# A change to a kernel

A Trainium2 kernel in raw Bass. Each change is traced through the code before it is run; then its result is given, and at the end why.

## The inputs

From the reference program:

~~~python
kernel_name = 'mk_cond_resid_d4_seqx_r4_1e3813'
~~~

The reference program's inputs, by name, type and shape:

~~~text
x: float32 [16, 256, 256]
cond_1024: float32 [16, 256]
L0_cond_Wx: float32 [256, 256]
L0_cond_Wh: float32 [256, 256]
L0_cond_b: float32 [256]
L1_cond_Wx: float32 [256, 1024]
L1_cond_Wh: float32 [256, 1024]
L1_cond_b: float32 [1024]
L2_cond_gate_w: float32 [768, 4]
L2_cond_gate_b: float32 [4]
L2_cond_time_w: float32 [256, 8]
L2_cond_time_b: float32 [8]
L2_cond_ew1: float32 [4, 256, 1024]
L2_cond_eb1: float32 [4, 1024]
L2_cond_ew2: float32 [4, 1024, 256]
L2_cond_eb2: float32 [4, 256]
L2_cond_sw1: float32 [256, 1024]
L2_cond_sb1: float32 [1024]
L2_cond_sw2: float32 [1024, 256]
L2_cond_sb2: float32 [256]
L3_cond_base_up: float32 [256, 256]
L3_cond_base_down: float32 [256, 256]
L3_cond_ln_gamma: float32 [256]
L3_cond_ln_beta: float32 [256]
L3_cond_W1: float32 [256, 256]
L3_cond_bias1: float32 [256]
L3_cond_W2: float32 [256, 8192]
L3_cond_bias2: float32 [8192]
~~~

## The kernel

This version passes the check below. Parts that the changes do not touch are left out, as marked.

~~~python
from contextlib import ExitStack
import concourse.bass as bass
import numpy as np
from concourse import mybir
F32 = mybir.dt.float32
F16 = mybir.dt.float16
I32 = mybir.dt.int32
ALU = mybir.AluOpType
ACT = mybir.ActivationFunctionType
AX_X = mybir.AxisListType.X
P = 128
B, T, D = 16, 256, 256
C = D // P
U = 16
NB = T // U
G = 8
H = 4
E = 4
SHARED = E
F = 1024
M = F // P
# ... lines 22 to 35 left out
def build_program(nc, a, out, scratch):
    ctx = ExitStack()
    with ctx:
# ... lines 39 to 44 left out
        WE = sb("WE", [P, 2 * (E + 1), 2, C * F], F16)
# ... lines 46 to 50 left out
        stage = [sb(f"stage{i}", [P, 2048], F32) for i in range(2)]
# ... lines 52 to 69 left out
        to = sb("to", [P, C * B], F32)
# ... lines 71 to 77 left out
        blocksum = sb("blocksum", [P, C * B, NB], F32)
# ... lines 79 to 99 left out
        cond = sb("cond", [B, D], F32)
        sq, ln = gel[0:B, 0, :], gel[0:B, 1, :]
        st = sb("st", [B, 4], F32)
        lnwb = GH[0:B].rearrange("b i h n -> b (i h n)").bitcast(F32)
        gamma, beta = lnwb[:, 0:D], lnwb[:, D:2 * D]
        lnT = sb("lnT", [P, C, B], F32)
        bias1 = sb("bias1", [P, C], F32)
        hidT = sb("hidT", [P, C, 2, B], F32)
        low_f = sb("low_f", [P, LOW_N], F32)
        low_bias = sb("low_bias", [P, LOW_N], F32)
        rows = sb("rows", [P, 2, Q * C, R, LOW_D], F16)
        bank = [ctx.enter_context(nc.psum_tensor(f"bank{i}", [P, 512], F32)) for i in range(8)]
        FIG, OB = bank[0:2], bank[2:4]
        RB, HB, YB = bank[4], bank[5:7], bank[7]
        low_bank = HB[0][:, 256:256 + LOW_N]
        x_bank = [bank[0:4], [*bank[5:8], bank[1]]]
        mid_bank = [bank[0:2], bank[6:8]]
        place = [0]
        def late(*shape):
            n = int(np.prod(shape))
            place[0] += n
            flat = seq[:, 2 * (place[0] - n):2 * place[0]].bitcast(F32)
            names = ["i", "j", "k", "l"][:len(shape)]
            return flat.rearrange(f"p ({' '.join(names)}) -> p {' '.join(names)}", **dict(zip(names, shape)))
        lg, pr, rank, w_be = [late(E, B) for _ in range(4)]
        g1, g2 = late(B), late(B)
        before = late(E, E, B)
        oh, oh_s = late(2, E, B), late(2, E, B)
        wmask = late(E, 3, B)
        wprod = late(2, E, 3, B)
        wslot = late(2, 3, B)
        tmp_bm, b1sel = late(2, B, M), late(2, B, M)
        tmp_y = late(C, 3 * B)
        ybias = late(C, 3, B)
        idx_f = late(2, B)
        xhl_flat = XHL[:].rearrange("p h c b t -> p (h c b t)")
        xin = xhl_flat.bitcast(F32).rearrange("p (s b d) -> p s b d", s=2, b=B)
        w2_in = stage[1].rearrange("p (c n) -> p c n", c=C)
        dead = stage[0]
        down, up, upT = [dead[:, i * C * D:(i + 1) * C * D].rearrange("p (c n) -> p c n", c=C) for i in range(3)]
        low = [stage[1][0:K3, 512 * i:512 * (i + 1)].bitcast(F16) for i in range(4)]
        adead = WE[:].rearrange("p j h n -> p (j h n)")
        X3 = seq[:, 2 * place[0]:2 * place[0] + 4096].rearrange("p (s h c t) -> p s h c t", s=4, h=2, c=C)
        MH = adead[:, 6144:8192].rearrange("p (s h c t) -> p s h c t", s=2, h=2, c=C)
        fdead = adead[:, 8192:16384].bitcast(F32)
        weff_f = fdead[:, 0:2048].rearrange("p (s q c n) -> p s q c n", s=2, q=2, c=C)
        beside = 2 * place[0] + 4096
        assert beside + 3072 <= 12288
        weff_home = {(0, 0): seq[:, beside:beside + 1024], (1, 0): seq[:, beside + 1024:beside + 2048],
                     (0, 1): seq[:, beside + 2048:beside + 3072], (1, 1): adead[:, 0:1024]}
        weff = {at: home.rearrange("p (h c n) -> p h c n", h=2, c=C) for at, home in weff_home.items()}
        early_f = dead[:, 3 * C * D:4 * C * D].rearrange("p (c n) -> p c n", c=C)
        EARLY = ((0, 0), (0, 1), (1, 0))
        EARLY_PAIR = B // 2 - 2
        mid = fdead[:, 2048:3072].rearrange("p (s c t) -> p s c t", s=2, c=C)
        y4 = fdead[:, 3072:4096].rearrange("p (s k d) -> p s k d", s=2, k=2)
        names = """ld_stage0 ld_stage1 ld_small ld_first ld_cond ld_bias ld_rnn
            ld_x0 ld_x1 ld_x2 ld_x3 ld_x4 ld_x5 ld_x6 ld_x7
            ld_updown ld_low0 ld_low1 ld_low2 ld_low3 st_scratch st_out0 st_out1
            a_whi v_wlo g_const v_const pe_x a_x v_x
            pe_cond v_cond a_cond v_gate pe_gate a_gate v_xr v_x2p v_sum
            a_xr p_xr pe_rx pe_r a_rh  p_rlo p_x1 p_x1h p_x1l
            ld_gate_bias p_gate_bias a_fig_seed a_o_seed pe_fig pe_o a_fig v_ig v_c2 a_tc v_hh v_h2 v_hl v_x2
            pe_h a_g v_gh v_gl pe_d v_y
            pe_mod v_seg v_oh v_wm v_idx v_ln a_ln v_own p_b1 p_bias pe_w2 v_low a_low v_lowlo ld_bias2
            pe_ad v_ad v_x3 pe_e0 pe_e1 v_e0 v_e1 a_e0 a_e1 v_w0 v_w1 a_x3 p_x3
            pe_id pe_mid a_mid v_mid pe_out a_out""".split()
        s = {n: sem(n) for n in names}
        block = ctx.enter_context(nc.Block())
        PIECE = 256
        N_RNN, N_LSTM, N_MATRIX = 1, 16, 8
        LSTM_SPLIT = N_RNN + N_LSTM
        SHARED_SPLIT = LSTM_SPLIT + 2 * N_MATRIX
        ALL_SPLIT = SHARED_SPLIT + 2 * E * N_MATRIX
        def rnn_piece():
            flat = lambda t: t.rearrange("p w c n -> p (w c n)")
            return flat(rnn_raw), S_RNN, flat(RW[:, HI]), flat(RW[:, LO])
        def lstm_piece(i):
            w, c, gate = i // 8, i // 4 % 2, i % 4
            scale = (S_LSTM, S_LSTM / 2)[w] * (2 if gate == 3 else 1)
            at = slice(gate * D, (gate + 1) * D)
            return (stage[w][:, (i % 8) * PIECE:(i % 8 + 1) * PIECE], scale, LW[:, HI, w, c, at], LW[:, LO, w, c, at])
        def shared_piece(i):
            w, at = i // N_MATRIX, slice(i % N_MATRIX * PIECE, (i % N_MATRIX + 1) * PIECE)
            j = 2 * SHARED + w
            return stage[w][:, at], (S_W1, S_W2)[w], WE[:, j, HI, at], WE[:, j, LO, at]
        def expert_piece(j, i):
            at = slice(i * PIECE, (i + 1) * PIECE)
            part_ = lambda h: WE[:, bass.ds(j, 1), h, at].rearrange("p o n -> p (o n)")
            return stage[0][:, at], S_W1, part_(HI), part_(LO)
        EXPERT_WINDOWS = (2, 4, 5, 6, 7, 9, 11, 12)
        def x_tiles(half, i):
            return X[:, i % C, 4 * (i // C):4 * (i // C) + 4, half * P:(half + 1) * P]
        def in_slot(b, slot):
            return b * 8 + (16 - 8 * slot)
        def in_quarter(b, r):
            return b * 4 + (16 - 4 * r)
        cols = lambda name, k: a[name].rearrange("(m p) -> p m", p=P)
        def small_tables(engine):
            small = [(sb1[:, :], cols("L2_cond_sb1", M)), (sb2[:, :], cols("L2_cond_sb2", C)),
                     (gate_w[:, :, :], a["L2_cond_gate_w"].rearrange("(f p) e -> p f e", p=P)),
                     (time_w[:, :, :], a["L2_cond_time_w"].rearrange("(c p) e -> p c e", p=P)),
                     (gate_b[:, :], a["L2_cond_gate_b"].rearrange("(e o) -> e o", o=1)),
                     (time_b[:, :], a["L2_cond_time_b"].rearrange("(k e) -> e k", k=2)),
                     ]
            small += [(eb1[:, e, :], a["L2_cond_eb1"][e].rearrange("(m p) -> p m", p=P)) for e in range(E)]
            small += [(eb2[:, e, :], a["L2_cond_eb2"][e].rearrange("(m p) -> p m", p=P)) for e in range(E)]
            assert len(small) == N_SMALL
            for dst, src in small:
                engine.dma_start(dst, src).then_inc(s["ld_small"], 16)
        def adapter_steps(engine, step):
            first, turns = 3, 2
            for b in range(first):
                step(b, b, b > 0, True, True, True)
            for i in range(turns):
                for k in range(4):
                    step(i * 4 + (first + k), (first + k) % 4, True, True, True, True)
            for b in range(first + 4 * turns, B + 1):
                step(b, b % 4, True, b < B, b + 1 < B, b + 2 < B)
        @block.sync
        def _(sp):
            with nc.allow_non_contiguous_dma(reason="small tables, once"):
                sp.dma_start(cond[:, :], a["cond_1024"]).then_inc(s["ld_cond"], 16)
                wide = lambda w: w.rearrange("(c p) n -> p c n", p=P)
                def load_x(half, quarter):
                    some = slice(4 * quarter, 4 * quarter + 4)
                    sp.dma_start(xin[:, half, some, :], a["x"][some, half * P:(half + 1) * P, :].rearrange("b t d -> t b d")
                                 ).then_inc(s[f"ld_x{half * 4 + quarter}"], 16)
                for quarter in range(4):
                    load_x(0, quarter)
                for w, name in enumerate(("L0_cond_Wx", "L0_cond_Wh")):
                    sp.dma_start(rnn_raw[:, w], wide(a[name])).then_inc(s["ld_rnn"], 16)
                sp.wait_ge(s["g_const"], 3)
                for row in (0, 32):
                    sp.dma_start(bias_rows[row:row + 1, 0:4 * D],
                                 a["L1_cond_b"].rearrange("(a n) -> a n", a=1)).then_inc(s["ld_bias"], 16)
                    sp.dma_start(bias_rows[row:row + 1, 4 * D:5 * D],
                                 a["L0_cond_b"].rearrange("(a n) -> a n", a=1)).then_inc(s["ld_bias"], 16)
                for w, name in enumerate(("L1_cond_Wx", "L1_cond_Wh")):
                    sp.dma_start(stage[w][:, :].rearrange("p (c n) -> p c n", c=C), wide(a[name])
                                 ).then_inc(s[f"ld_stage{w}"], 16)
                for quarter in range(4):
                    load_x(1, quarter)
                for i, tile in enumerate(FIG_TILES + O_TILES):
                    sp.dma_start(gate_bias[:, i:i + 1], a["L1_cond_b"][tile * P:(tile + 1) * P].rearrange("(p o) -> p o", o=1)
                                 ).then_inc(s["ld_gate_bias"], 16)
                small_tables(sp)
                sp.wait_ge(s["v_wlo"], N_RNN + N_LSTM // 2)
                sp.dma_start(stage[0][:, :].rearrange("p (c n) -> p c n", c=C), wide(a["L2_cond_sw1"])
                             ).then_inc(s["ld_stage0"], 16)
# ... lines 250 to 276 stand in the diff
                sp.wait_ge(s["a_low"], Q * C)
                sp.wait_ge(s["v_lowlo"], Q * C)
                for g in range(Q * C):
                    for place, h in enumerate((HI, LO, HI) if g // C in LEFT else (HI, HI, LO)):
                        for t in range(4):
                            at = g % C * P + t * LOW_D
                            dst = scratch[place, :, g // C, at:at + LOW_D].rearrange("(b r) d -> b r d", r=R)
                            sp.dma_start(dst, rows[32 * t:32 * t + B, h, g]).then_inc(s["st_scratch"], 16)
                sp.wait_ge(s["st_scratch"], N_SCRATCH)
            def load_low(b, r):
                sp.dma_start(low[r], scratch[:, bass.ds(b * R, R), :, :].rearrange("h r q d -> h r (q d)")
                             ).then_inc(s[f"ld_low{r}"], 16)
            def store_out(b, slot):
                sp.wait_ge(s["a_out"], b * 2 + 2)
                sp.dma_start(out[bass.ds(b, 1), :, :].rearrange("o (k p) d -> p (o k) d", p=P),
                             y4[:, slot]).then_inc(s[f"st_out{slot}"], 16)
            def step(b, r, prev, this, next1, next2):
                if not isinstance(b, int) or b + 4 < B:
                    sp.wait_ge(s["pe_e1"], b + 1)
                    load_low(b + 4, r)
                if prev:
                    store_out(b - 1, (r + 1) % 2)
            for b in range(4):
                load_low(b, b)
            adapter_steps(sp, step)
            for slot in range(2):
                sp.wait_ge(s[f"st_out{slot}"], 16 * (B // 2))
        @block.gpsimd
        def _(pool):
            nc.gpsimd.memset(idf[:], 0.0).then_inc(s["g_const"], 1)
            nc.gpsimd.memset(id64[:], 0.0).then_inc(s["g_const"], 1)
            nc.gpsimd.memset(bias_rows[:], 0.0).then_inc(s["g_const"], 1)
            pool.wait_ge(s["g_const"], 3)
            for ident, one in ((idf, 1.0), (id64, S_AD)):
                nc.gpsimd.affine_select(out=ident[:], in_=ident[:], compare_op=ALU.not_equal, fill=one,
                                        base=0, pattern=[[-1, P]], channel_multiplier=1
                                        ).then_inc(s["g_const"], 1)
            def rnn_step(blk, r):
                n = blk * U + r
                slot = r % 2
                x = X[:, :, :, bass.ds(blk * U + r, 1)].rearrange("p c b o -> p (c b o)")
                h = rf[:, slot].rearrange("p c b -> p (c b)")
                x1 = x1s[:, slot].rearrange("p c b -> p (c b)")
                pool.wait_ge(s["a_rh"], n + 1)
                nc.gpsimd.tensor_tensor(RH[:, slot, LO], rf[:, slot], RH[:, slot, HI], ALU.subtract
                                        ).then_inc(s["p_rlo"], 1)
                nc.gpsimd.tensor_tensor(x1, x, h, ALU.add).then_inc(s["p_x1"], 1)
                xs = XS[:, (r // G) % 2]
                nc.gpsimd.tensor_tensor(xs[:, HI, :, r % G, :],
                                        X[:, :, :, bass.ds(blk * U + r, 1)].rearrange("p c b o -> p c (b o)"),
                                        rf[:, slot], ALU.add).then_inc(s["p_x1h"], 1)
                pool.wait_ge(s["p_x1"], 2 * n + 1)
                pool.wait_ge(s["p_x1h"], n + 1)
                nc.gpsimd.tensor_tensor(xs[:, LO, :, r % G, :], x1s[:, slot], xs[:, HI, :, r % G, :],
# ... lines 331 to 340 left out
            for part_, scale in ((slice(0, 4), S_LSTM), (slice(4, 6), 2 * S_LSTM), (slice(6, 8), S_LSTM)):
                nc.gpsimd.tensor_scalar(gate_bias[:, part_], gate_bias[:, part_], scale, None, ALU.mult
                                        ).then_inc(s["p_gate_bias"], 1)
            for it in range(NB - 1):
# ... lines 345 to 372 left out
            pool.wait_ge(s["v_y"], NB + 1)
# ... lines 374 to 389 left out
        def _(act):
            act.sem_inc(s["a_g"], M)
            with nc.allow_non_contiguous_dma(reason="small tables, once"):
                for dst, src in ((gamma[:, :], a["L3_cond_ln_gamma"].partition_broadcast(B)),
                                 (beta[:, :], a["L3_cond_ln_beta"].partition_broadcast(B)),
                                 (bias1[:, :], cols("L3_cond_bias1", C)),
                                 (AW1[:, :, :], a["L3_cond_W1"].rearrange("(c p) n -> p c n", p=P))):
                    act.dma_start(dst, src).then_inc(s["ld_first"], 16)
# ... lines 398 to 411 left out
            act.wait_ge(s["ld_rnn"], 32)
            weight_hi(rnn_piece())
            for m in range(C):
                if m == 0:
                    act.wait_ge(s["pe_cond"], 3)
                    act.wait_ge(s["ld_first"], 16 * N_FIRST)
# ... lines 418 to 452 left out
                                         [P, tiles.stop - tiles.start, steps * B]), ACT.Copy).then_inc(s[done], 1)
            def seeds(it, u, last):
                if u % H == H - 1 and not (last and u >= U - 2 * H):
                    seed(it * U + u + 1, FIG[u // H % 2], slice(0, 6), H, "a_fig_seed")
                if u % G == G - 1 and not last:
                    seed(it * U + u + 1, OB[u // G], slice(6, 8), G, "a_o_seed")
            def x_hi(blk, c):
                act.wait_ge(s["pe_rx"], blk)
                nc.scalar.activation(XR[:, HI, c], X[:, c, :, blk * U:(blk + 1) * U].rearrange("p b t -> p t b"),
                                     ACT.Copy).then_inc(s["a_xr"], 1)
            def gelu(tile, m, scale, bias, banks):
                act.wait_ge(s["pe_h"], tile + 1)
                act.wait_ge(s["v_gl"], tile - 1)
                nc.scalar.activation(gel[:, m % 2, :], banks[m % len(banks)][:, 0:256], ACT.Gelu_apprx_tanh,
                                     scale=scale, bias=bias).then_inc(s["a_g"], 1)
            def shared_gelu(tile, m):
                act.wait_ge(s["pe_h"], tile + 1)
                act.wait_ge(s["v_gl"], tile - 1)
                nc.scalar.activation(gel[:, m % 2, :], HB[m % 2][:, 0:256], ACT.Gelu_apprx_tanh,
                                     scale=1 / S_W1, bias=sb1[:, m:m + 1])
                act.wait_ge(s["pe_d"], tile - 3)
                nc.scalar.activation(GH[:, m % 4, HI], HB[m % 2][:, 0:256], ACT.Gelu_apprx_tanh,
                                     scale=1 / S_W1, bias=sb1[:, m:m + 1]).then_inc(s["a_g"], 1)
            piece = 0
            for r in range(U):
                rnn_step(0, r)
                if r in X_HI_FIRST:
                    x_hi(1, X_HI_FIRST.index(r))
                for _ in range(LSTM_PIECES[r]):
                    if piece % 8 == 0:
                        act.wait_ge(s[f"ld_stage{piece // 8}"], 16)
                    weight_hi(lstm_piece(piece))
                    piece += 1
            def block_steps(it, first, last, matrix=False):
                for u in range(U):
                    lstm_gates(it, u)
                    if not last:
                        rnn_step(it + 1, u)
                    lstm_cell(it, u)
                    seeds(it, u, last)
                    if not first:
                        for kind, m in FILL[u]:
                            if kind == "h":
                                shared_gelu(it * M + m, m)
                    if it < NB - 2 and u in X_HI:
                        x_hi(it + 2, X_HI.index(u))
                    for i in SHARED_PIECES[u] if first else ():
                        if i % N_MATRIX == 0:
                            act.wait_ge(s[f"ld_stage{i // N_MATRIX}"], 32)
                        if i == 0:
                            act.wait_ge(s["v_const"], 6)
                        weight_hi(shared_piece(i))
                    if matrix and u == HI_WINDOW:
# ... lines 506 to 513 stand in the diff
                nc.scalar.activation(rows[:, HI, bass.ds(g, 1)].rearrange("p o r d -> p d (o r)"),
                                     low_f[:].rearrange("p (d r) -> p d r", r=R), ACT.Copy, scale=S_LOW
                                     ).then_inc(s["a_low"], 1)
            block_steps(0, True, False)
            for it in range(1, 2 * E + 1):
                block_steps(it, False, False, matrix=True)
            for it in range(2 * E + 1, NB - 1):
                block_steps(it, False, False)
            block_steps(NB - 1, False, True)
            for m in range(M):
                shared_gelu(NB * M + m, m)
                if m == 1:
                    act.wait_ge(s["v_gate"], 3)
                    nc.scalar.activation(pr, lg, ACT.Exp).then_inc(s["a_gate"], 1)
                    nc.scalar.preload_act_table_set(GELU_TANH_SET)
            act.wait_ge(s["p_b1"], 2 * E - 1)
            def x3_hi(b, slot):
                if not isinstance(b, int) or b >= 4:
                    act.wait_ge(s["pe_id"], b - 3)
                nc.scalar.activation(X3[:, slot, HI], X[:, :, bass.ds(b, 1), :].rearrange("p c o t -> p c (o t)"),
                                     ACT.Copy).then_inc(s["a_x3"], 1)
            def weff_hi(n, b, slot, first):
                act.wait_ge(s[f"v_e{n}"], b + 1)
                if not first:
                    act.wait_ge(s[("pe_mid", "pe_out")[n]], b * 2 - 2)
                src = early_f if (n, b) in EARLY else weff_f[:, slot, n]
                nc.scalar.activation(weff[slot, n][:, HI], src, ACT.Copy).then_inc(s[f"a_e{n}"], 1)
            def routed_pair(i):
                for n in range(4 * M):
                    j = n % (2 * M)
                    slot, m = j // M, j % M
                    gelu((NB + 1) * M + i * (4 * M) + n, j, 1 / S_W1,
                         b1sel[:, slot, bass.ds(i * 2 + n // (2 * M), 1), m:m + 1].rearrange("p a b -> p (a b)"),
                         bank[0:4])
                    if i == EARLY_PAIR and n in (12, 20, 28):
                        e = EARLY[n // 8 - 1]
                        weff_hi(*e, e[1], True)
            for i in range(B // 2 - 1):
                routed_pair(i)
            act.wait_ge(s["v_x3"], 6 + 6 * 2)
            for b in range(2):
                x3_hi(b, b)
            routed_pair(B // 2 - 1)
            nc.scalar.preload_act_table_set(GELU_SET)
            def step(b, r, prev, this, next1, next2):
                slot = r % 2
                if next2:
                    x3_hi(b + 2, (r + 2) % 4)
                if this:
                    for m in range(C):
                        act.wait_ge(s["pe_mid"], b * 2 + m + 1)
                        if m == 0 and (not isinstance(b, int) or b >= 2):
                            act.wait_ge(s["v_mid"], b * 2 - 2)
                        nc.scalar.activation(mid[:, slot, m, :], mid_bank[slot][m][:, 0:256], ACT.Gelu,
# ... lines 568 to 581 left out
        def _(dve):
# ... lines 583 to 593 left out
            def weight_lo(n, piece):
                view, scale, hi, lo = piece
                dve.wait_ge(s["a_whi"], n + 1)
                V.scalar_tensor_tensor(lo, view, scale, hi, ALU.mult, ALU.subtract).then_inc(s["v_wlo"], 1)
# ... lines 598 to 605 left out
            dve.wait_ge(s["ld_cond"], 16)
# ... lines 607 to 626 left out
            dve.wait_ge(s["ld_first"], 16 * N_FIRST)
# ... lines 628 to 633 left out
            dve.wait_ge(s["ld_bias"], 64)
# ... lines 635 to 646 left out
            def split_x2(blk, piece):
                at = bass.ds(blk * U, U)
                if piece == 0:
                    dve.wait_ge(s["v_x2"], blk * U + U)
                    V.tensor_copy(xhl[:, HI, :, at], xcb[:, :, at]).then_inc(s["v_x2p"], 1)
                elif piece == 1:
                    dve.wait_ge(s["v_x2p"], blk * 2 + 1)
                    V.tensor_tensor(xhl[:, LO, :, at], xcb[:, :, at], xhl[:, HI, :, at], ALU.subtract
                                    ).then_inc(s["v_x2p"], 1)
                else:
                    half = slice((piece - 2) * B, (piece - 1) * B)
                    V.reduce_sum(blocksum[:, half, bass.ds(blk, 1)], xcb[:, half, at], AX_X).then_inc(s["v_sum"], 1)
            def split_last(part_):
                lo, hi_, at = ((0, 12, 0), (12, U, 2))[part_]
                t = slice((NB - 1) * U + lo, (NB - 1) * U + hi_)
                dve.wait_ge(s["v_x2"], (NB - 1) * U + hi_)
                V.tensor_copy(xhl[:, HI, :, t], xcb[:, :, t]).then_inc(s["v_x2p"], 1)
                dve.wait_ge(s["v_x2p"], (NB - 1) * 2 + at + 1)
                V.tensor_tensor(xhl[:, LO, :, t], xcb[:, :, t], xhl[:, HI, :, t], ALU.subtract
                                ).then_inc(s["v_x2p"], 1)
            def add_y(blk):
                dve.wait_ge(s["pe_d"], blk * M + 2 * M)
                at = bass.ds(blk * U, U)
                V.scalar_tensor_tensor(xcb[:, :, at], YB[:, :].rearrange("p (a t) -> p a t", t=U), 1 / S_W2,
                                       xcb[:, :, at], ALU.mult, ALU.add).then_inc(s["v_y"], 1)
# ... lines 672 to 675 left out
            def split_g(tile, m):
# ... lines 677 to 679 left out
                dve.wait_ge(s["v_gh"], tile + 1 - (NB + 1) * M)
# ... lines 681 to 728 left out
            def cut_sums(h):
                if h == HI:
                    dve.wait_ge(s["v_x2p"], 2 * (NB - 1))
                for k, (lo, hi_) in enumerate(spans):
                    free(V.reduce_sum(part[:, h, k, :], xhl[:, h, :, lo:hi_], AX_X))
            def seg_sums():
                dve.wait_ge(s["v_sum"], 2 * (NB - 1))
                for seg, (lo, hi_) in enumerate(((0, cut[0]), (cut[0] + 1, cut[1]), (cut[1] + 1, NB - 1))):
# ... lines 737 to 770 left out
            def add_bias(g):
                dve.wait_ge(s["pe_w2"], g + 1)
                dve.wait_ge(s["ld_bias2"], g * 64 + 64)
                V.tensor_tensor(low_f[:], low_bank, low_bias[:], ALU.add).then_inc(s["v_low"], 1)
# ... lines 775 to 779 left out
            def block_steps(it, first, last, xr, matrix=False):
                for u in range(U):
# ... lines 782 to 791 left out
                    for i in SHARED_PIECES[u] if first else ():
                        weight_lo(LSTM_SPLIT + i, shared_piece(i))
# ... lines 794 to 797 left out
                    if matrix and u in EXPERT_WINDOWS:
                        i = EXPERT_WINDOWS.index(u)
                        weight_lo((it - 1) * N_MATRIX + (SHARED_SPLIT + i), expert_piece(it - 1, i))
# ... lines 801 to 807 left out
            dve.wait_ge(s["ld_small"], 16 * N_SMALL)
            for it in range(1, 2 * E + 1):
                block_steps(it, False, False, True, matrix=True)
            for it in range(2 * E + 1, NB - 2):
                block_steps(it, False, False, True)
            block_steps(NB - 2, False, False, False)
            block_steps(NB - 1, False, True, False)
            split_last(1)
            for k in (2, 3):
                split_x2(NB - 1, k)
# ... lines 818 to 829 left out
            def split_next():
                m = next(tail_tile)
                shared_lo(NB * M + m, m)
# ... lines 833 to 838 left out
            ahead = pr.rearrange("p (j o) b -> p j o b", o=1).to_broadcast([P, E, E, B])
            ours = pr.rearrange("p (o e) b -> p o e b", o=1).to_broadcast([P, E, E, B])
            link(V.tensor_tensor(before, ahead, ours, ALU.is_gt))
# ... lines 842 to 859 left out
            add_y(NB - 1)
# ... lines 861 to 890 left out
            def routed_split(i, n):
                split_g((NB + 1) * M + i * (4 * M) + n, n)
            def routed_out(b, k, seg):
                lo, hi_ = SEGMENTS[seg]
                if seg == 0:
                    dve.wait_ge(s["pe_d"], (NB + 1) * M + b * (2 * M) + (k + 1) * M)
# ... lines 897 to 911 left out
            def weff_lo(n, b, slot):
                dve.wait_ge(s[f"a_e{n}"], b + 1)
                src = early_f if (n, b) in EARLY else weff_f[:, slot, n]
                V.tensor_tensor(weff[slot, n][:, LO], src, weff[slot, n][:, HI], ALU.subtract
                                ).then_inc(s[f"v_w{n}"], 1)
            def early_matrix(n):
                k, stage_ = divmod(n - 8, 8)
# ... lines 919 to 974 left out
        def _(pe):
# ... lines 976 to 983 left out
            pe.wait_ge(s["ld_cond"], 16)
# ... lines 985 to 1010 left out
            pe.wait_ge(s["ld_first"], 16 * N_FIRST)
# ... lines 1012 to 1028 left out
                                     lambda h: XR[:, h, c].rearrange("p t b -> p (t b)"), False)
                last.then_inc(s["pe_rx"], 1)
            def rnn_step(blk, r):
                n = blk * U + r
                old = (r + 1) % 2
                z = RB[:, :].rearrange("p (m t b) -> p m t b", m=C, t=U)
                if not isinstance(n, int) or n > 0:
                    pe.wait_ge(s["a_rh"], n)
                for m in range(C):
                    for c in range(C):
                        for h in (HI, LO):
                            MM(z[:, m, r], RW[:, h, 1, c, m * P:(m + 1) * P], RH[:, old, HI, c],
                               start=False, stop=False, skip_group_check=True)
                if not isinstance(n, int) or n > 0:
                    pe.wait_ge(s["p_rlo"], n)
                for m in range(C):
                    for c in range(C):
                        last = MM(z[:, m, r], RW[:, HI, 1, c, m * P:(m + 1) * P], RH[:, old, LO, c],
                                  start=False, stop=(c == C - 1), skip_group_check=True)
                last.then_inc(s["pe_r"], 1)
            def lstm_step(blk, u):
                n = blk * U + u
                old = (u + 1) % 2
                def tile_at(bank_, steps, i, tile):
                    at = i * steps * B + u % steps * B
                    return bank_[:, at:at + B], tile
                fig = [tile_at(FIG[u // H % 2], H, i, tile) for i, tile in enumerate(FIG_TILES)]
                o = [tile_at(OB[u // G], G, i, tile) for i, tile in enumerate(O_TILES)]
                if not isinstance(n, int) or n > 0:
                    pe.wait_ge(s["v_hh"], n)
                for gates, done in ((fig, "pe_fig"), (o, "pe_o")):
                    for z, tile in gates:
                        for c in range(C):
                            for h in (HI, LO):
                                MM(z, LW[:, h, 1, c, tile * P:(tile + 1) * P], LH[:, old, HI, c],
                                   start=False, stop=False, skip_group_check=True)
                    if gates is fig and (not isinstance(n, int) or n > 0):
                        pe.wait_ge(s["v_hl"], n)
                    for z, tile in gates:
                        for c in range(C):
                            last = MM(z, LW[:, HI, 1, c, tile * P:(tile + 1) * P], LH[:, old, LO, c],
                                      start=False, stop=(c == C - 1), skip_group_check=True)
                    last.then_inc(s[done], 1)
            def hidden(tile, w, x, bank_, free):
                free()
                for c in range(C):
                    last = three(bank_[:, 0:256], lambda h: w(h, c), lambda h: x(h, c), c == 0, c == C - 1)
                last.then_inc(s["pe_h"], 1)
            def down_(tile, j, w, first, last_, ybank):
                pe.wait_ge(s["v_gl"], tile + 1)
                for c in range(C):
                    last = three(ybank[:, c * 256:(c + 1) * 256], lambda h: w(h, c),
                                 lambda h: GH[:, j % 4, h], first and c == 0, last_)
                last.then_inc(s["pe_d"], 1)
# ... lines 1083 to 1088 stand in the diff
                hidden(tile, lambda h, c: SW1[:, h, c, m * P:(m + 1) * P],
                       lambda h, c: XHL[:, h, c, :, bass.ds(blk * U, U)], HB[m % 2], free)
# ... lines 1091 to 1101 stand in the diff
                              w2_in[:, c, t * LOW_N:(t + 1) * LOW_N], start=(c == 0), stop=(c == C - 1),
                              skip_group_check=True)
                if c == C - 1:
                    last.then_inc(s["pe_w2"], 1)
            def lstm_x(bank_, i, tile, group, steps, fresh):
                n = (steps.stop - steps.start) * B
                z = bank_[:, i * n:(i + 1) * n]
                if fresh:
                    MM(z, bias_pad[:, tile * P:(tile + 1) * P], ones_pad[:, 0:n], start=(i == 0), stop=False,
                       skip_group_check=True)
                for c in range(C):
                    three(z, lambda h: LW[:, h, 0, c, tile * P:(tile + 1) * P],
                          lambda h: XS[:, group, h, c, steps].rearrange("p t b -> p (t b)"), False)
            def fig_x(turn, i):
                part_ = turn % (U // H)
                if i == 0 and turn >= 2:
                    pe.wait_ge(s["a_fig_seed"], turn - 1)
                lstm_x(FIG[part_ % 2], i, FIG_TILES[i], part_ * H // G, slice(part_ * H % G, part_ * H % G + H),
                       turn < 2)
            def o_x(turn, i):
                if i == 0 and turn >= 2:
                    pe.wait_ge(s["a_o_seed"], turn - 1)
                lstm_x(OB[turn % 2], i, O_TILES[i], turn % 2, slice(0, G), turn < 2)
            pe.wait_ge(s["v_wlo"], N_RNN)
            pe.wait_ge(s["v_const"], 5)
            pe.wait_ge(s["v_cond"], 3)
            pe.wait_ge(s["a_cond"], 2)
            rnn_x(0)
            for r in range(U):
                rnn_step(0, r)
                if r in X_STEPS:
                    transpose_x(1, r - X_STEPS[0])
                if r >= FIG_STEP:
                    if r == FIG_STEP:
                        pe.wait_ge(s["p_x1l"], H)
                        pe.wait_ge(s["v_wlo"], N_RNN + N_LSTM // 2)
                        pe.wait_ge(s["v_const"], 6)
                    fig_x(0, r - FIG_STEP)
            pe.wait_ge(s["a_rh"], U)
            rnn_x(1)
            pe.wait_ge(s["p_x1l"], U)
            for i in range(C):
                o_x(0, i)
            pe.wait_ge(s["v_wlo"], LSTM_SPLIT)
            pe.wait_ge(s["v_x"], 12)
            def modulation():
                pe.wait_ge(s["v_seg"], 1)
                pe.wait_ge(s["a_rh"], T)
                for k in range(2):
                    for c in range(C):
                        last = MM(RB[0:E, (1 + k) * B:(2 + k) * B], time_w[:, c, k * E:(k + 1) * E],
                                  silu[:, c * B:(c + 1) * B], start=(k == c == 0), stop=(c == C - 1),
                                  skip_group_check=True)
                last.then_inc(s["pe_mod"], 1)
            def logits():
                pe.wait_ge(s["v_gate"], 1)
                pe.wait_ge(s["v_seg"], 2)
                for f in range(6):
                    MM(RB[0:E, 0:B], gate_w[:, f, :], gate_in[:, f // 2, (f % 2) * B:(f % 2 + 1) * B],
                       start=False, stop=False, skip_group_check=True)
            def last_logits():
                pe.wait_ge(s["v_sum"], 2 * NB)
                for c in range(C):
                    last = MM(RB[0:E, 0:B], gate_last[:, c, :], blocksum[:, c * B:(c + 1) * B, NB - 1],
                              start=False, stop=(c == C - 1), skip_group_check=True)
                last.then_inc(s["pe_gate"], 1)
            def spread_logits():
                pe.wait_ge(s["v_gate"], 2)
                MM(RB[:, P:P + E * B], ones_e[:, :], lg_diag[:].rearrange("p e b -> p (e b)"), start=True, stop=True,
                   skip_group_check=True).then_inc(s["pe_gate"], 1)
            def block_steps(it, first, last, rx, matrix=False):
                for u in range(U):
                    lstm_step(it, u)
                    if not last:
                        rnn_step(it + 1, u)
                    elif u == 7:
                        modulation()
                    elif u == 11:
                        logits()
                    if u == 0:
                        pe.wait_ge(s["p_x1l"], it * U + U)
                    part_ = (u // H + 1) % (U // H)
                    if part_ > 0 or not last:
                        if u == U - H:
                            pe.wait_ge(s["p_x1l"], it * U + (U + G))
                        for i in ((0, 1), (2,), (3, 4), (5,))[u % H]:
                            fig_x(it * (U // H) + u // H + 1, i)
                    if u == 0:
                        for i in range(C):
                            o_x(2 * it + 1, i)
                    if u == U - 1 and not last:
                        for i in range(C):
                            o_x(2 * it + 2, i)
                    if not first:
                        for kind, m in FILL[u]:
                            if kind == "h":
                                shared_hidden(it - 1, m)
                            else:
                                shared_down(it - 1, m)
                    if matrix:
                        if u in LOW_WINDOWS:
                            done = [m for kind, m in sum(FILL[:u], []) if kind == "h" and m % 2 == 0][-1]
                            low_rank(it - 1, LOW_WINDOWS.index(u), (it - 1) * M + (M + done))
                if rx:
# ... lines 1206 to 1212 stand in the diff
                block_steps(it, False, False, True)
            block_steps(NB - 2, False, False, False)
            block_steps(NB - 1, False, True, False)
            for j in range(M + 2):
                if j < M:
                    shared_hidden(NB - 1, j)
                if j == 0:
                    last_logits()
                if j == 1:
                    spread_logits()
                if j >= 2:
                    shared_down(NB - 1, j - 2)
            pe.wait_ge(s["ld_updown"], 32)
            pe.wait_ge(s["a_g"], (NB + 1) * M)
            for l in range(C):
                for kk in range(C):
                    last = nc.tensor.transpose(bank[5][:, l * 256 + kk * P:l * 256 + (kk + 1) * P],
                                               up[:, kk, l * P:(l + 1) * P], idf[:])
            last.then_inc(s["pe_ad"], 1)
            pe.wait_ge(s["v_idx"], 1)
            pe.wait_ge(s["v_wlo"], ALL_SPLIT)
            we = WE[:].rearrange("p j h n -> p (j h n)")
            def expert_of(b, k):
                return pe.value_load(idx[0:1, k, bass.ds(b, 1)], min_val=0, max_val=E - 1)
            def routed_hidden(b, j, expert):
                m = j % M
                tile = (NB + 1) * M + b * (2 * M) + j
                hidden(tile, lambda h, c: we[:, bass.ds(expert * (4 * C * F) + ((h * C + c) * F + m * P), P)],
                       lambda h, c: XHL[:, h, c, bass.ds(b, 1), :].rearrange("p o t -> p (o t)"),
                       bank[j % 4], lambda: pe.wait_ge(s["a_g"], tile - 3))
            def routed_down(b, j, expert):
                k, m = j // M, j % M
                if m == 0:
                    pe.wait_ge(s["v_x3"], b * 6 + 3 + 3 * k)
                down_((NB + 1) * M + b * (2 * M) + j, j,
                      lambda h, c: we[:, bass.ds(expert * (4 * M * D) + (((2 + h) * M + m) * D + c * P), P)],
                      m == 0, m == M - 1, [YB, bank[6]][k])
            def routed_pair(i, last):
                batches = [i * 2, i * 2 + 1]
                experts = {0: expert_of(i * 2, 0)}
                if not last:
                    batches.append(i * 2 + 2)
                for n in range(4 * M):
                    if i == EARLY_PAIR and n % 8 == 4 and n < 24:
                        if n == 20:
                            pe.wait_ge(s["v_ad"], 1)
                        matrix(*EARLY[n // 8], EARLY[n // 8][1], n != 12)
                    for t, job in ((n + 2, routed_hidden), (n, routed_down)):
                        p_, j = t // (2 * M), t % (2 * M)
                        if p_ < len(batches):
                            if t // M not in experts:
                                experts[t // M] = expert_of(batches[p_], j // M)
                            job(batches[p_], j, experts[t // M])
# ... lines 1266 to 1330 left out
LOW_N = 256
LOW_D = LOW_N // R
# ... lines 1333 to 1352 left out
~~~

## The check

Each version is built for the chip and then run in the instruction-level simulator with its race detector on. The run must end, and the outputs must be finite and agree with the reference within bounds. A version can fail by a data race, a semaphore race, a deadlock, NaN or inf, wrong values, a read of memory that it has not written, or a refusal by the build. The simulator fills memory that was never written with NaN and refuses most reads of bytes that still belong to an earlier tile.

## Change 1, to the kernel above

~~~diff
--- before.py
+++ after.py
@@ -250,27 +250,46 @@
                 sp.wait_ge(s["v_wlo"], LSTM_SPLIT)
                 sp.dma_start(stage[1][:, :].rearrange("p (m n) -> p m n", m=M), wide(a["L2_cond_sw2"])
                              ).then_inc(s["ld_stage1"], 16)
-                for j in range(2 * E):
-                    def load_expert():
-                        sp.wait_ge(s["v_wlo"], SHARED_SPLIT + j * N_MATRIX if j else LSTM_SPLIT + N_MATRIX)
-                        src = a[("L2_cond_ew1", "L2_cond_ew2")[j % 2]][j // 2]
-                        sp.dma_start(stage[0][:, :].rearrange("p (c n) -> p c n", c=(C, M)[j % 2]), wide(src)
-                                     ).then_inc(s["ld_stage0"], 16)
-                    if j == 0:
-                        load_expert()
-                        sp.wait_ge(s["v_wlo"], SHARED_SPLIT)
+                def load_piece(i):
+                    j, k = divmod(i, N_MATRIX)
+                    sp.wait_ge(s["v_wlo"], SHARED_SPLIT + i + 1 - N_MATRIX if j else LSTM_SPLIT + k + 1)
+                    src = a[("L2_cond_ew1", "L2_cond_ew2")[j % 2]][j // 2]
+                    at = slice(k * PIECE, (k + 1) * PIECE)
+                    if j % 2 == 0:
+                        c, cols_ = divmod(k * PIECE, F)
+                        src = src[c * P:(c + 1) * P, cols_:cols_ + PIECE]
                     else:
-                        sp.wait_ge(s["pe_w2"], j)
-                        sp.wait_ge(s["v_low"], j)
-                    for t in range(4):
-                        at = j * 1024 + t * LOW_N
-                        sp.dma_start(low_bias[32 * t:32 * t + 32, :],
-                                     a["L3_cond_bias2"][at:at + LOW_N].partition_broadcast(2 * B)
-                                     ).then_inc(s["ld_bias2"], 16)
-                    sp.dma_start(w2_in, wide(a["L3_cond_W2"])[:, :, j * 1024:(j + 1) * 1024]
+                        src = src[k * P:(k + 1) * P, :]
+                    sp.dma_start(stage[0][:, at], src).then_inc(s["ld_stage0"], 16)
+                def load_low_part(j, k):
+                    if k == 0:
+                        if j == 0:
+                            sp.wait_ge(s["v_wlo"], SHARED_SPLIT)
+                        else:
+                            sp.wait_ge(s["pe_w2"], j)
+                            sp.wait_ge(s["v_low"], j)
+                        for t in range(4):
+                            at = j * 1024 + t * LOW_N
+                            sp.dma_start(low_bias[32 * t:32 * t + 32, :],
+                                         a["L3_cond_bias2"][at:at + LOW_N].partition_broadcast(2 * B)
+                                         ).then_inc(s["ld_bias2"], 16)
+                    at = slice(k * LOW_N, (k + 1) * LOW_N)
+                    sp.dma_start(w2_in[:, :, at], wide(a["L3_cond_W2"])[:, :, j * 1024 + k * LOW_N:j * 1024 + (k + 1) * LOW_N]
                                  ).then_inc(s["ld_stage1"], 16)
-                    if j > 0:
-                        load_expert()
+                total = 2 * E * N_MATRIX
+                for i in range(N_MATRIX):
+                    load_piece(i)
+                for k in range(4):
+                    load_low_part(0, k)
+                ahead = N_MATRIX
+                for it in range(1, NB - 1):
+                    for k in range(8):
+                        if ahead < total:
+                            load_piece(ahead)
+                            ahead += 1
+                        if it < 2 * E and k == 8 - 1:
+                            for q in range(4):
+                                load_low_part(it, q)
                 sp.wait_ge(s["v_wlo"], ALL_SPLIT)
                 for dst, name in ((down, "L3_cond_base_down"), (up, "L3_cond_base_up")):
                     sp.dma_start(dst, wide(a[name])).then_inc(s["ld_updown"], 16)
@@ -506,8 +525,7 @@
                         low_hi(it - 1)
                     if matrix and u in EXPERT_WINDOWS:
                         i = EXPERT_WINDOWS.index(u)
-                        if i == 0:
-                            act.wait_ge(s["ld_stage0"], it * 16 + 32)
+                        act.wait_ge(s["ld_stage0"], 32 + 16 * ((it - 1) * N_MATRIX + i + 1))
                         weight_hi(expert_piece(it - 1, i))
             def low_hi(g):
                 act.wait_ge(s["v_low"], g + 1)
@@ -1083,6 +1101,8 @@
             def shared_hidden(blk, m):
                 tile = blk * M + (M + m)
                 def free():
+                    if blk == 0 and m == 0:
+                        pe.wait_ge(s["v_wlo"], LSTM_SPLIT + N_MATRIX)
                     if m == 0:
                         pe.wait_ge(s["v_x2p"], blk * 2 + (4 if blk == NB - 1 else 2))
                     pe.wait_ge(s["a_g"], tile - 1)
@@ -1091,11 +1111,13 @@
             def shared_down(blk, m):
                 if m == 0:
                     pe.wait_ge(s["v_y"], blk + 1)
+                    if blk == 0:
+                        pe.wait_ge(s["v_wlo"], SHARED_SPLIT)
                 down_(blk * M + (M + m), m, lambda h, c: SW2[:, h, m, c * P:(c + 1) * P],
                       m == 0, m == M - 1, YB)
             def low_rank(g, c, tile):
                 if c == 0:
-                    pe.wait_ge(s["ld_stage1"], g * 16 + 48)
+                    pe.wait_ge(s["ld_stage1"], g * 64 + 96)
                     pe.wait_ge(s["a_g"], tile + 1)
                 for t in range(4):
                     last = MM(low_bank[32 * t:32 * t + 32, :], hidT[:, c].rearrange("p o b -> p (o b)"),
@@ -1206,7 +1228,6 @@
                     pe.wait_ge(s["a_rh"], it * U + 2 * U)
                     rnn_x(it + 2)
             block_steps(0, True, False, True)
-            pe.wait_ge(s["v_wlo"], SHARED_SPLIT)
             for it in range(1, 2 * E + 1):
                 block_steps(it, False, False, True, matrix=True)
             for it in range(2 * E + 1, NB - 2):
~~~

### Trace

1. Hunks in order.
   - SP: `load_expert` (one DMA per expert matrix into `stage[0]`) becomes `load_piece(i)`: 64 DMAs of `[128, 256]`, each adding 16 to `ld_stage0`. The `w2_in` load becomes four column DMAs per group on `ld_stage1`. The waits on `v_wlo`, `pe_w2` and `v_low` are rearranged.
   - ACT: the wait on `ld_stage0` moves from once per block to once per piece, at `32 + 16 * ((it - 1) * N_MATRIX + i + 1)`.
   - PE `shared_hidden` and `shared_down`: new `v_wlo` waits at block 0.
   - PE `low_rank`: the `ld_stage1` threshold becomes `g * 64 + 96`.
   - PE: the `v_wlo >= SHARED_SPLIT` wait after block 0 is removed.

2. Constants: C=2, M=8, E=4, NB=16, N_MATRIX=8. LSTM_SPLIT=17, SHARED_SPLIT=33, ALL_SPLIT=33+64=97. `total` is 64.

3. Are the right bytes loaded? For even j, `ew1[j//2]` is [256, 1024] and the old view put (c, n) at c*1024+n.
   - Piece k=0 gives c=0, columns 0..255, at 0..255. Piece k=5 gives divmod(1280, 1024) = (1, 256), at 1280..1535. This agrees.
   - For odd j, `ew2` is [1024, 256], and row block k goes to k*256, which is the old `(m n)` place.
   - Source and destination are both [128, 256]. `expert_piece` reads `stage[0][:, i*PIECE:(i+1)*PIECE]`, the same slice, so the data is right.

4. Is a slot overwritten while it is still read?
   - Piece 0 waits `v_wlo >= 18`. Shared piece 0, the former user of slot 0, is the 18th `weight_lo`, and `weight_lo` first waits `a_whi`, so the ACT read is also finished.
   - Piece 7 waits 25, after shared piece 7.
   - Piece 8 (j=1, k=0) waits 33+8+1-8 = 34, which is expert piece 0's low half. Piece 63 waits 33+63+1-8 = 89, which is piece 55's low half.
   - The overwrite is ordered in every slot. The later `down`/`up` load waits 97, which covers all pieces.

5. Can SP block for ever?
   - Pieces 0..7 need only block 0's shared splits. Low part 0 waits 33, also reached through block 0.
   - At it=1, pieces 8..15 wait 34..41, reached in ACT/DVE block 1 from pieces 0..7 already issued. Then low part 1 waits `pe_w2 >= 1` and `v_low >= 1`, both from group 0, whose data is already issued.
   - At it=7, pieces 56..63 wait 82..89, then low part 7. The pieces that ACT needs in block it were issued in SP turn it-1, so no cycle appears in the printed waits. After it=7, `ahead` is 64 and turns 8..14 do nothing.

6. `ld_stage1` totals: 16 (LSTM), 32 (sw2), then 64 per group. Group 0 reaches 96, group 1 reaches 160, group 7 reaches 544 = 7*64+96. Could another DMA help to meet 96? Group 1's parts are issued only after `pe_w2 >= 1`, hence after PE has passed the 96 wait. All four outstanding DMAs are required for the value, so this wait has one meaning.

7. Same question for `ld_stage0` at 16 and 32. The sw1 load waits `v_wlo >= 9`, after the first load was consumed. Piece 0 waits 18, after ACT passed the 32 wait. Only one DMA is outstanding there, so both values are sound.

8. Now the per-piece values. SP issues pieces 0, 1, ..., 7 with only `v_wlo` thresholds 18, 19, ..., 25 between them. Those are met in block 0 by splitting the shared pieces; none of them mentions completion of an earlier piece DMA.
   - ACT first waits `ld_stage0 >= 48` in block 1, for piece 0. Eight DMAs may be outstanding then, each to add 16 to this one semaphore.
   - The Trainium skill's DMA page says the 16 comes from up to 16 engines that finish independently. It says two in-flight DMAs sharing a semaphore can satisfy a threshold before the first has landed.
   - Thus 48 = 32 + 16 may be made of, say, 12 from piece 0 and 4 from piece 1.

9. Does anything order piece 1's increment after ACT's 48 wait?
   - Piece 1's issue needs `v_wlo >= 19`, shared piece 1's low half, a block 0 event. ACT's wait at 48 comes in block 1. The increment is therefore not ordered behind that wait.
   - Does the single SP queue order completion? The same page says completion is not FIFO per issuing engine, so it does not.
   - ACT's engine order and DVE's `a_whi` waits constrain the consumers, not the DMA engines.

10. A middle trip repeats it. Piece 8 is issued after `v_wlo >= 34` and piece 9 after 35, both during block 1. ACT waits 32+16*9 = 176 for piece 8 in block 2, with piece 9 and more possibly outstanding. Within a matrix only the eighth wait (160 for piece 7) names the sum of all eight, and even then piece 8 can be issued once piece 0 is split, before ACT reaches that wait. The last value, 32+16*64 = 1056, is the full total and alone is unambiguous. The deleted code had one `ld_stage0` DMA outstanding for each wait.

11. Remaining: PE waits.
   - `shared_hidden(0, 0)` waits 25, all of sw1's eight low pieces, and the high ones precede them. `shared_down(0, 0)` waits 33, all of sw2's. PE is in order, so later m inherit these. `it` runs over Python ranges, so `blk == 0` is met at it=1.
   - The removed wait guarded `SW1` and `SW2`; both have replacements. Expert weights are still guarded by `v_wlo >= ALL_SPLIT` before the routed tail.

12. Legality: the DMA slices are SBUF partition-first, with 2-D or 3-D sources inside the permitted block; `load_low_part`'s destination `[128, 2, 256]` equals its source. No space grows.

13. Weighing: addresses, slot reuse, PE waits and progress all close. The fault is the sharing of `ld_stage0` by several outstanding piece DMAs with intermediate thresholds; the wait at 48 is the first place. It is a structural ambiguity on every schedule that lets pieces 0 and 1 overlap or both be pending, and a race detector should report it as a semaphore race before any stale value matters. The associated possible stale read of `stage[0]` ranks behind it. The forecast is a failure by a semaphore race.

Verdict before the run: it fails with a semaphore race (chance of passing: 14 in 100).

### Result

The version failed with a semaphore race.

~~~text
SemaphoreRace: Activation (I-3002) waits for semaphore $100 ld_stage0 >= 48, which can be met by SP (I-97) (incremented it to 48) and also by SP (I-111) (incremented it to 160): on hardware the wait may pass after either.
~~~

## Trying a fix

Step 8 of the trace found this fault: ACT's wait 48 was meant for piece 0 (I-97), but the slot loads up to piece 7 (I-111, total 160) share `ld_stage0`. Each slot needs its own semaphore, at both the load and the wait.

~~~diff
--- before.py
+++ after.py
@@ -164,5 +164,6 @@
             pe_mod v_seg v_oh v_wm v_idx v_ln a_ln v_own p_b1 p_bias pe_w2 v_low a_low v_lowlo ld_bias2
             pe_ad v_ad v_x3 pe_e0 pe_e1 v_e0 v_e1 a_e0 a_e1 v_w0 v_w1 a_x3 p_x3
-            pe_id pe_mid a_mid v_mid pe_out a_out""".split()
+            pe_id pe_mid a_mid v_mid pe_out a_out
+            ld_piece0 ld_piece1 ld_piece2 ld_piece3 ld_piece4 ld_piece5 ld_piece6 ld_piece7""".split()
         s = {n: sem(n) for n in names}
         block = ctx.enter_context(nc.Block())
@@ -261,5 +262,5 @@
                     else:
                         src = src[k * P:(k + 1) * P, :]
-                    sp.dma_start(stage[0][:, at], src).then_inc(s["ld_stage0"], 16)
+                    sp.dma_start(stage[0][:, at], src).then_inc(s[f"ld_piece{k}"], 16)
                 def load_low_part(j, k):
                     if k == 0:
@@ -526,5 +527,5 @@
                     if matrix and u in EXPERT_WINDOWS:
                         i = EXPERT_WINDOWS.index(u)
-                        act.wait_ge(s["ld_stage0"], 32 + 16 * ((it - 1) * N_MATRIX + i + 1))
+                        act.wait_ge(s[f"ld_piece{i}"], it * 16)
                         weight_hi(expert_piece(it - 1, i))
             def low_hi(g):
~~~

Piece `i + 8` starts only after `v_wlo` counts piece `i`'s low half, which follows ACT's wait through `a_whi`. Each slot therefore has one load outstanding, and `it * 16` is its full total. Eight semaphores join 102 printed names, inside 256 unless reserved ones crowd them. `ld_stage0` keeps 16 and 32, and each `ld_stage1` threshold is a full total. The remaining risk is a hidden fault from the removed PE wait. A pass is likely. Chance of passing: 88 in 100.

The patched version passed the check.

The run bears out the forecast: with the patch the check raises no race, and no second fault appears, though the patched version was not run on a chip. The patch cures the fault. Slot k's next load follows the split of its previous piece, and so ACT's wait for it. The body of `weight_hi`, where `a_whi` must be raised, is left out, so that link rests on the printed wait in `weight_lo` and on the passing check. Loads of different slots can still be pending together, so the prefetch stays; the price is eight semaphores.

## Why change 1 failed

An increment that a wait did not count is safe when ordered after that wait, or after the increments that the wait counted; here, for the wait at 48, the loads of pieces 1 to 7 had neither. The rule that their arrivals may mix is the one the trace takes from the Trainium skill's DMA page.

Before the change, `load_expert` held each matrix's DMA until the previous matrix in `stage[0]` was fully split.

A chip can be harmed: `weight_hi` may read `stage[0]` before its piece lands. No chip run shows it.

The trace in hindsight. The forecast was right. Steps 8 and 9 decided it, and the result confirms the wait that step 13 names as the first place.

Step 5's progress argument and step 11's "later m inherit these" lean on the tables `SHARED_PIECES` and `FILL`, which are left out. The patched version keeps the piece-by-piece loads and the new PE waits and passes, so neither led to a deadlock or a race in that run. The stale read of `stage[0]` that step 13 ranks second has the same root, and the patched version closes it too.

To carry over. When DMAs that share a semaphore are awaited one by one, as the pieces of a split load are, check for every intermediate threshold that each later DMA's increment is ordered after that wait or after the increments that the wait counted. One semaphore per in-flight slot, with the slot's next DMA issued only after that slot's wait has passed, closes it here. Issuing the later DMA only after the wait, or waiting for the full total of every DMA that can be pending, closes it as well.
